# A change to a kernel

A Trainium2 kernel in raw Bass. Each change is traced through the code before it is run; then its result is given, and at the end why.

## The reference

~~~python
import numpy as np
import jax
import jax.numpy as jnp
def _softmax(x, axis=-1):
    return jax.nn.softmax(x, axis=axis)
def _gelu(x):
    return jax.nn.gelu(x, approximate=True)
def _silu(x):
    return jax.nn.silu(x)
def _sigmoid(x):
    return jax.nn.sigmoid(x)
def _layernorm(x, axis=-1, eps=1e-05):
    m = jnp.mean(x, axis=axis, keepdims=True)
    v = jnp.var(x, axis=axis, keepdims=True)
    return (x - m) / jnp.sqrt(v + eps)
def _scatter_add(tgt, idx, src, axis=0):
    return tgt.at[idx].add(src)
def _segment_sum(src, seg, n):
    return jax.ops.segment_sum(src, seg, n)
kernel_name = 'mk_prb_d1_jaxref_r4_0d889c'
def setup_inputs(seed: int=0):
    np.random.seed(seed)
    _w = jnp.asarray
    def _L0_attn_setup():
        import jax, jax.numpy as jnp
        import numpy as np
        B, S, E, H = (2, 512, 512, 16)
        NOPE, ROPE, VD = (128, 64, 128)
        QH = NOPE + ROPE
        LORA = 128
        ROPE_THETA = 10000.0
        EPS = 1e-06
        def _rope(xp, cos, sin):
            d2 = xp.shape[-1] // 2
            x1, x2 = (xp[..., :d2], xp[..., d2:])
            return jnp.concatenate([x1 * cos - x2 * sin, x2 * cos + x1 * sin], axis=-1)
        key = jax.random.key(seed)
        ks = jax.random.split(key, 5)
        sd = lambda n: 1.0 / np.sqrt(n)
        return {'x': jax.random.normal(ks[0], (B, S, E), jnp.float32), 'wq': jax.random.normal(ks[1], (E, H * QH), jnp.float32) * sd(E), 'wkv_a': jax.random.normal(ks[2], (E, LORA + ROPE), jnp.float32) * sd(E), 'wkv_b': jax.random.normal(ks[3], (LORA, H * (NOPE + VD)), jnp.float32) * sd(LORA), 'wo': jax.random.normal(ks[4], (H * VD, E), jnp.float32) * sd(H * VD), 'kv_norm_scale': jnp.ones((LORA,), jnp.float32)}
    _L0_attn_in = _L0_attn_setup()
    def _L0_ffn_setup():
        import math
        import jax, jax.numpy as jnp
        import numpy as np
        DIM = 512
        RANK = 8
        B, T = (4, 1024)
        def _orthogonal(key, n):
            a = jax.random.normal(key, (n, n), dtype=jnp.float32)
            q, r = jnp.linalg.qr(a)
            q = q * jnp.sign(jnp.diagonal(r))[None, :]
            return q
        key = jax.random.key(seed)
        kx, kf = jax.random.split(key)
        x = jax.random.normal(kx, (B, T, DIM), dtype=jnp.float32)
        fkeys = jax.random.split(kf, RANK)
        factors = jnp.stack([_orthogonal(fkeys[r], DIM) * (r + 1) ** (-0.5) for r in range(RANK)])
        bias = jnp.zeros((DIM,), dtype=jnp.float32)
        return {'x': x, 'factors': factors, 'bias': bias}
    _L0_ffn_in = _L0_ffn_setup()
    _d = {'L0_attn_x': _L0_attn_in['x'], 'L0_attn_wq': _L0_attn_in['wq'], 'L0_attn_wkv_a': _L0_attn_in['wkv_a'], 'L0_attn_wkv_b': _L0_attn_in['wkv_b'], 'L0_attn_wo': _L0_attn_in['wo'], 'L0_attn_kv_norm_scale': _L0_attn_in['kv_norm_scale'], 'L0_ffn_factors': _L0_ffn_in['factors'], 'L0_ffn_bias': _L0_ffn_in['bias']}
    _x0 = _d['L0_attn_x']
    _d['L0_attn_x'] = jax.random.normal(jax.random.fold_in(jax.random.key(seed), 1), (1, 2048, 512), dtype=_x0.dtype)
    del _x0
    return _d
def reference(L0_attn_x, L0_attn_wq, L0_attn_wkv_a, L0_attn_wkv_b, L0_attn_wo, L0_attn_kv_norm_scale, L0_ffn_factors, L0_ffn_bias):
    def _L0_attn_ref(x, wq, wkv_a, wkv_b, wo, kv_norm_scale):
        import jax, jax.numpy as jnp
        import numpy as np
        B, S, E, H = (2, 512, 512, 16)
        NOPE, ROPE, VD = (128, 64, 128)
        QH = NOPE + ROPE
        LORA = 128
        ROPE_THETA = 10000.0
        EPS = 1e-06
        def _rope(xp, cos, sin):
            d2 = xp.shape[-1] // 2
            x1, x2 = (xp[..., :d2], xp[..., d2:])
            return jnp.concatenate([x1 * cos - x2 * sin, x2 * cos + x1 * sin], axis=-1)
        b, s, _ = x.shape
        q = (x @ wq).reshape(b, s, H, QH).transpose(0, 2, 1, 3)
        q_nope, q_pe = (q[..., :NOPE], q[..., NOPE:])
        kva = x @ wkv_a
        ckv, k_pe = (kva[..., :LORA], kva[..., LORA:])
        ckv = ckv * jax.lax.rsqrt(jnp.mean(ckv * ckv, axis=-1, keepdims=True) + EPS)
        ckv = ckv * kv_norm_scale
        kv = (ckv @ wkv_b).reshape(b, s, H, NOPE + VD).transpose(0, 2, 1, 3)
        k_nope, v = (kv[..., :NOPE], kv[..., NOPE:])
        pos = jnp.arange(s, dtype=jnp.float32)
        inv = 1.0 / ROPE_THETA ** (jnp.arange(0, ROPE, 2, dtype=jnp.float32) / ROPE)
        ang = pos[:, None] * inv
        cos, sin = (jnp.cos(ang), jnp.sin(ang))
        q_pe = _rope(q_pe, cos, sin)
        k_pe = _rope(k_pe[:, None, :, :], cos, sin)
        qs = jnp.concatenate([q_nope, q_pe], axis=-1)
        ks_ = jnp.concatenate([k_nope, jnp.broadcast_to(k_pe, (b, H, s, ROPE))], axis=-1)
        scale = QH ** (-0.5)
        scores = jnp.einsum('bhqd,bhkd->bhqk', qs, ks_) * scale
        causal = jnp.tril(jnp.ones((s, s), dtype=bool))
        scores = jnp.where(causal, scores, jnp.finfo(scores.dtype).min)
        attn = jax.nn.softmax(scores, axis=-1)
        out = jnp.einsum('bhqk,bhkd->bhqd', attn, v)
        out = out.transpose(0, 2, 1, 3).reshape(b, s, H * VD)
        return out @ wo
    def _L0_ffn_ref(x, factors, bias):
        import math
        import jax, jax.numpy as jnp
        import numpy as np
        DIM = 512
        RANK = 8
        B, T = (4, 1024)
        def _orthogonal(key, n):
            a = jax.random.normal(key, (n, n), dtype=jnp.float32)
            q, r = jnp.linalg.qr(a)
            q = q * jnp.sign(jnp.diagonal(r))[None, :]
            return q
        rank = factors.shape[0]
        mixed = jnp.einsum('btd,rde->bte', x, factors)
        mixed = mixed / math.sqrt(rank) + bias
        return mixed
    x = L0_attn_x
    xn = _layernorm(x, axis=-1)
    x = x + _L0_attn_ref(xn, L0_attn_wq, L0_attn_wkv_a, L0_attn_wkv_b, L0_attn_wo, L0_attn_kv_norm_scale) + _L0_ffn_ref(xn, L0_ffn_factors, L0_ffn_bias)
    return x
_drawn_inputs = setup_inputs
def setup_inputs(seed=0):
    import zlib
    import numpy as np
    out = dict(_drawn_inputs(seed))
    spreads = {'L0_attn_kv_norm_scale': (1.0, 0.2), 'L0_ffn_bias': (0.0, 0.1)}
    factors = {}
    for name, (base, spread) in spreads.items():
        noise = np.random.default_rng([zlib.crc32(name.encode()), seed]).standard_normal(out[name].shape)
        drawn = base * np.exp(spread * noise) if base else spread * noise
        out[name] = jnp.asarray(drawn.astype(out[name].dtype))
    for name, factor in factors.items():
        out[name] = (out[name] * factor).astype(out[name].dtype)
    return out
~~~

## The kernel

This version passes the check below. Parts that the changes do not touch are left out, as marked.

~~~python
from contextlib import ExitStack
import numpy as np
import concourse.bass as bass
from concourse import mybir
F32, F32R = mybir.dt.float32, mybir.dt.float32r
F16, BF16 = mybir.dt.float16, mybir.dt.bfloat16
ALU = mybir.AluOpType
ACT = mybir.ActivationFunctionType
AX_X = mybir.AxisListType.X
P = 128
S, E, H = 2048, 512, 16
NOPE, ROPE, VD, LORA, RANK = 128, 64, 128, 128, 8
QH, HALF = NOPE + ROPE, ROPE // 2
CH = 512
NT, NC, KE, QT = S // P, S // CH, E // P, CH // P
SCALE = QH ** -0.5
FIRST = [sum(QT * (i + 1) for i in range(c)) for c in range(NC + 1)]
HT = FIRST[NC]
BT = 2 * HT
LAG, AHEAD = 2, 22
NB = H // 2
NEG = -1.0e30
HEADROOM = float(np.log(32.0)) / SCALE
PERIOD = {"tile": BT, "unit": 2 * NC, "head": 2}
def where(tile):
    h, s = divmod(tile, HT)
    c = max(c for c in range(NC) if FIRST[c] <= s)
    return h, c, s - FIRST[c], h * NC + c
class Silent:
    def then_inc(self, *a, **k):
        return self
    matmul = transpose = activation = tensor_copy = tensor_tensor = tensor_scalar = then_inc
    tensor_reduce = tensor_tensor_reduce = scalar_tensor_tensor = reciprocal = memset = then_inc
    bn_stats = bn_aggr = affine_select = dma_start = wait_ge = then_inc
class Counts:
    def __init__(self, sems):
        self.sems = sems
        self.at = {(part, s): {} for part in ("pre", "body", "last") for s in sems}
        self.total = {k: 0 for k in self.at}
        self.dry, self.part, self.it, self.seen, self.own = True, None, 0, {}, None
    def bias(self, s):
        return max(0, self.total["body", s] - self.total["pre", s])
    def begin(self, part, it):
        self.part, self.it, self.seen = part, it, {}
    def inc(self, ins, s, key, n=1):
        if self.dry:
            self.total[self.part, s] += n
            self.at[self.part, s][key] = self.total[self.part, s]
        ins.then_inc(self.sems[s], n)
    def wait(self, eng, s, key):
        if self.dry:
            return
        name, scope, index = key[:3]
        earlier = (name, scope, index + PERIOD[scope]) + tuple(key[3:])
        pre, body = self.total["pre", s], self.total["body", s]
        here = self.at[self.part, s]
        if self.part == "pre":
            if key not in here:
                raise KeyError((s, key))
            offset, done = self.bias(s), here[key]
        else:
            offset = self.bias(s) + pre
            if key in here:
                done = here[key]
            elif earlier in self.at["body", s]:
                done = self.at["body", s][earlier] - body
            else:
                raise KeyError((self.part, s, key))
        if self.seen.get(s, -10 ** 9) >= done:
            return
        self.seen[s] = done
        if self.part == "body":
            eng.wait_ge(self.sems[s], self.it * body + (offset + done))
            if self.own:
                eng.sem_inc(self.own, 1)
        else:
            eng.wait_ge(self.sems[s], offset + done + (body * (NB - 1) if self.part == "last" else 0))
    def wait_all(self, eng, part):
        for s in self.sems:
            n = self.bias(s) + self.total["pre", s]
            if part == "last":
                n += body_n(self, s)
            if n:
                eng.wait_ge(self.sems[s], n)
def body_n(counts, s):
    return counts.total["body", s] * (NB - 1) + counts.total["last", s]
def build(nc, x, wq, wkv_a, wkv_b, wo, kvs, factors, bias, rope_t, rope_n, out):
    ctx = ExitStack()
    with ctx:
        def sb(name, shape, dt):
            return ctx.enter_context(nc.sbuf_tensor(name, shape, dt))
# ... lines 92 to 98 left out
        vL = sb("vL", [P, NT, LORA], F16)
        acc = sb("acc", [P, NT, E], F32)
# ... lines 101 to 113 left out
        esum = sb("esum", [P, 2, CH], F32)
        oH = sb("oH", [P, CH], F32R)
        oL = sb("oL", [P, CH], F32R)
        junk = sb("junk", [P, CH], BF16)
        gmax = sb("gmax", [P, NC, QT * NC], F32)
        rmax = sb("rmax", [P, 2, QT], F32)
        rden = sb("rden", [P, QT], F32)
        ident = sb("ident", [P, P], F32)
        identr = sb("identr", [P, P], F32R)
# ... lines 123 to 129 left out
        mv = sb("mv", [P, NT, 2], F32)
        rstd = sb("rstd", [P, 2, NT], F32)
        ssq = sb("ssq", [P, 3, NT], F32)
        ps = ctx.enter_context(nc.psum_tensor("ps", [P, 8, CH], F32))
        SB, GB, OB, MB = 0, 2, 4, 6
# ... lines 135 to 146 left out
        stash = nc.dram_tensor("rope_stash", [NC, 2, P, CH], F32).ap()
# ... lines 148 to 153 left out
        sems = {n: ctx.enter_context(nc.semaphore("s_" + n)) for n in names}
        cn = Counts(sems)
        idle = {w: ctx.enter_context(nc.semaphore("idle_" + w)) for w in ("dve", "sp")}
        wait, inc = cn.wait, cn.inc
        misc = {"n": 0}
        def f(ap):
            return ap.bitcast(F32)
        def three(e, o, a, b, first=True, last=True):
            e.matmul(o, a[0], b[0], start=first, stop=False)
            e.matmul(o, a[0], b[1], start=False, stop=False)
            return e.matmul(o, a[1], b[0], start=False, stop=last)
        def bank(e, who, key, previous):
            n = misc["n"]
            misc["n"] += 1
            if who == "pe" and previous[n % 2] is not None:
                wait(e, "free", previous[n % 2])
            previous[n % 2] = key
            return ps[:, MB + n % 2, :]
        prev = {"v": [None, None]}
        def split(e, who, key, src, hi, lo):
            if who == "act":
                wait(e, "M", key)
                inc(e.activation(hi, src, ACT.Copy), "hi", key)
            if who == "dve":
                wait(e, "hi", key)
                inc(e.tensor_tensor(lo, src, f(hi), ALU.subtract), "free", key)
        def constants(e, who):
            k = ("const", "unit", 0)
            if who == "pool":
# ... lines 183 to 187 left out
                inc(e.memset(ident[:, :], 0.0), "pool", ("zero", "unit", 0))
                wait(e, "pool", ("zero", "unit", 0))
                e.affine_select(out=ident[:, :], in_=ident[:, :], compare_op=ALU.not_equal, fill=1.0,
                                base=0, pattern=[[-1, P]], channel_multiplier=1)
# ... lines 192 to 199 left out
                inc(e.tensor_copy(upper[:, :], umask), "free", k)
        def first_loads(e, who):
            k = ("ld", "unit", 0)
            if who == "sp":
# ... lines 204 to 207 left out
                for c in range(1, NC):
# ... lines 209 to 212 left out
                    if c == 1:
                        e.dma_start(ropen[:, :, :, :], rope_n).then_inc(sems["d_c"], 16)
                        e.dma_start(scl[:, :], kvs.rearrange("(p a) -> p a", a=1)).then_inc(sems["d_c"], 16)
                        cn_add("d_c", k, 32)
                        inc(e.dma_start(biasb, bias.rearrange("(a n) -> a n", a=1).broadcast_to([P, E])
                                        ), "d_c", k, 16)
        def cn_add(s, key, n):
            if cn.dry:
                cn.total[cn.part, s] += n
                cn.at[cn.part, s][key] = cn.total[cn.part, s]
        def split_wa(e, who):
            k = ("wa", "unit", 0)
            if who == "act":
                wait(e, "d_w", ("ld", "unit", 0))
                inc(e.activation(wa[0], wa_f, ACT.Copy), "hi", k)
            if who == "dve":
                wait(e, "hi", k)
                inc(e.tensor_tensor(wa[1], wa_f, f(wa[0]), ALU.subtract), "free", k)
        def norm_stats(e, who, c):
            ts = slice(QT * c, QT * c + QT)
            if who == "dve":
# ... lines 234 to 238 left out
                for t in range(QT * c, QT * c + QT):
                    ins = e.bn_aggr(mv[:, t, :], stats[:, t, :])
                inc(ins, "free", ("var", "unit", c))
                wait(e, "hi", ("sd", "unit", c))
                inc(e.reciprocal(rstd[:, 1, ts], rstd[:, 0, ts]), "free", ("rstd", "unit", c))
            if who == "act":
                wait(e, "pool", ("const", "unit", 0))
                wait(e, "free", ("var", "unit", c))
                inc(e.activation(rstd[:, 0, ts], mv[:, ts, 1], ACT.Sqrt, bias=eps[:, 0:1]), "hi",
                    ("sd", "unit", c))
        def transpose_x(e, who, t):
            k = ("xt", "unit", t)
            b = bank(e, who, k, prev["v"])
            xn = esum[:, t % 2, :]
            if who == "dve":
                wait(e, "free", ("rstd", "unit", t // QT))
                if t >= 2:
                    wait(e, "M", ("xt", "unit", t - 2))
                inc(e.tensor_scalar(xn, acc[:, t, :], mv[:, t, 0:1], rstd[:, 1, t:t + 1],
                                    ALU.subtract, ALU.mult), "free", ("xn", "unit", t))
            if who == "pe":
                wait(e, "pool", ("const", "unit", 0))
                wait(e, "free", ("xn", "unit", t))
                for k4 in range(KE):
                    ins = e.transpose(b[:, k4 * P:(k4 + 1) * P], xn[:, k4 * P:(k4 + 1) * P], ident[:, :])
                inc(ins, "M", k)
            if who == "pool":
                wait(e, "d_c", ("ld", "unit", 0))
                wait(e, "free", ("xn", "unit", t))
                inc(e.tensor_tensor(acc[:, t, :], acc[:, t, :], biasb, ALU.add), "pool",
                    ("bias", "unit", t))
            cols = slice(t * P, t * P + P)
            split(e, who, k, b.rearrange("p (k n) -> p k n", k=KE), xTh[:, :, cols], xTl[:, :, cols])
        def latent(e, who, p2):
            k = ("kva", "unit", p2)
            b = bank(e, who, k, prev["v"])[:, 0:2 * QH].rearrange("p (t n) -> p t n", t=2)
# ... lines 275 to 313 left out
                inc(e.tensor_tensor(ktmp[:, 1, :, :], lo, sin, ALU.mult), "free", k)
                wait(e, "free", k)
                e.tensor_tensor(r1, r1, ktmp[:, 0, :, :], ALU.subtract)
                inc(e.tensor_tensor(r2, r2, ktmp[:, 1, :, :], ALU.add), "free", ("rope", "unit", p2))
                wait(e, "free", ("rope", "unit", p2))
                inc(e.tensor_copy(kk[:, :, LORA + ROPE:2 * P], kk[:, :, LORA:LORA + ROPE]), "free",
                    ("kk", "unit", p2))
# ... lines 321 to 368 left out
        def split_ff(e, who):
            for k4 in range(KE):
                k = ("ff", "unit", k4)
                if who == "act":
                    wait(e, "pool", ("fac", "unit", RANK * KE - KE + k4))
                    inc(e.activation(ff[0][:, k4, :], fsum[k4], ACT.Copy), "hi", k)
                if who == "dve":
                    wait(e, "hi", k)
                    inc(e.tensor_tensor(ff[1][:, k4, :], fsum[k4], f(ff[0][:, k4, :]), ALU.subtract),
                        "free", k)
# ... lines 379 to 394 left out
        def head0():
            return cn.it * 2
# ... lines 397 to 415 left out
        def load_kv(e, who, h, first=False):
            if who == "sp":
                if first:
                    wait(e, "free", ("rope", "unit", NT // 2 - 1))
                else:
                    wait(e, "M", ("wvt", "head", h - 1))
                inc(e.dma_start(wkv[:, :], wkv_b[:, bass.ds((head0() + h) * 2 * P, 2 * P)]), "d_wkv",
                    ("wkv", "head", h), 16)
            if who == "dve":
                wait(e, "d_c", ("ld", "unit", 0)) if cn.part == "pre" else None
                wait(e, "d_wkv", ("wkv", "head", h))
                inc(e.tensor_scalar(wkv[:, :], wkv[:, :], scl[:, 0:1], None, ALU.mult), "free",
                    ("kvs", "head", h))
        def wq_transpose(e, who, h):
            k = ("tq", "head", h)
            b = bank(e, who, k, prev["v"])
            if who == "pe":
                wait(e, "d_wst", ("wq", "head", h))
                for k4 in range(KE):
                    ins = e.transpose(b[:, k4 * P:(k4 + 1) * P], wst[:, k4, :], ident[:, :])
                inc(ins, "M", k)
            if who == "act" and not (cn.part == "pre"):
                wait(e, "M", ("wvo", "head", h - 1))
            split(e, who, k, b.rearrange("p (k n) -> p k n", k=KE), wX[0][:, :, :], wX[1][:, :, :])
        def wk_transpose(e, who, h):
            k = ("tk", "head", h)
            b = bank(e, who, k, prev["v"])[:, 0:P]
            if who == "pe":
                wait(e, "free", ("kvs", "head", h))
                inc(e.transpose(b, wkv[:, 0:P], ident[:, :]), "M", k)
            split(e, who, k, b, wKT[0][:, :], wKT[1][:, :])
        def w_abs(e, who, h):
            k = ("wabs", "head", h)
            b = bank(e, who, k, prev["v"])
            if who == "pe":
                wait(e, "free", ("tq", "head", h))
                wait(e, "free", ("tk", "head", h))
                for k4 in range(KE):
                    ins = three(e, b[:, k4 * P:(k4 + 1) * P], [w[:, k4, :] for w in wX],
                                [w[:, :] for w in wKT])
                inc(ins, "M", k)
            split(e, who, k, b.rearrange("p (k n) -> p k n", k=KE), wAbs[0][:, :, :], wAbs[1][:, :, :])
        def w_pe(e, who, h):
            k = ("pew", "head", h)
            if who == "act":
                wait(e, "d_wst", ("wpe", "head", h))
                if cn.part != "pre":
                    wait(e, "M", ("pe", "unit", (h - 2) * NC + NC - 1))
                inc(e.activation(wPe[0][:, :, :], wst[:, :, :], ACT.Copy), "hi", k)
            if who == "dve":
                wait(e, "hi", k)
                inc(e.tensor_tensor(wPe[1][:, :, :], wst[:, :, :], f(wPe[0][:, :, :]), ALU.subtract),
                    "free", k)
        def wv_transpose(e, who, h):
            k = ("wvt", "head", h)
            b = bank(e, who, k, prev["v"])[:, 0:P]
            if who == "pe":
                wait(e, "free", ("kvs", "head", h))
                inc(e.transpose(b, wkv[:, P:2 * P], ident[:, :]), "M", k)
            split(e, who, k, b, wVT[0][:, :], wVT[1][:, :])
        def w_o(e, who, h):
            k = ("wos", "head", h)
            if who == "act":
                wait(e, "d_wst", ("wo", "head", h))
                wait(e, "M", ("wabs", "head", h) if cn.part == "pre" else ("wabs", "head", h))
                inc(e.activation(wX[0][:, :, :], wst[:, :, :], ACT.Copy), "hi", k)
            if who == "dve":
                wait(e, "hi", k)
                inc(e.tensor_tensor(wX[1][:, :, :], wst[:, :, :], f(wX[0][:, :, :]), ALU.subtract),
                    "free", k)
        def w_vo(e, who, h):
            k = ("wvo", "head", h)
            b = bank(e, who, k, prev["v"])
            if who == "pe":
                wait(e, "free", ("wos", "head", h))
                ins = three(e, b, [w[:, :] for w in wVT], [w[:, :, :].rearrange("p k n -> p (k n)") for w in wX])
                inc(ins, "M", k)
            split(e, who, k, b, wVo[0][:, :], wVo[1][:, :])
# ... lines 494 to 507 left out
        def last_tile(u):
            h, c = divmod(u, NC)
            return ("s", "tile", h * HT + FIRST[c + 1] - 1)
        def load_table(e, who, u, *after):
            if who == "sp":
                for a in after:
                    wait(e, *a)
                c = u % NC
                inc(e.dma_start(tab[:, :, :], rope_t[:, :, c * CH:(c + 1) * CH]), "d_tab",
                    ("tab", "unit", u), 16)
# ... lines 518 to 534 left out
                inc(e.tensor_tensor(sin[ROPE:P, :], b[0:ROPE, :], sin[ROPE:P, :], ALU.mult), "free", k)
# ... lines 536 to 551 left out
        def fill(e, u, lohi, b):
            c = u % NC
            lo, hi = lohi
            for half in range(2):
                src = slice((2 * half + b) * HALF, (2 * half + b + 1) * HALF)
                dst = half * HALF
                e.dma_start(f(q[dst:dst + HALF, c, 2, :]), hi[src, :]).then_inc(sems[f"d_q{c}"], 16)
                e.dma_start(f(q[dst:dst + HALF, c, 3, :]), hi[src, :]).then_inc(sems[f"d_q{c}"], 16)
                cn_add(f"d_q{c}", None, 32)
                inc(e.dma_start(f(q[ROPE + dst:ROPE + dst + HALF, c, 2, :]), lo[src, :]), f"d_q{c}",
                    ("qr", "unit", u), 16)
        def q_rope_second(e, who, u):
            if who == "sp":
                wait(e, "d_stash", ("pe", "unit", u - NC))
                wait(e, "S", last_tile(u - NC))
                fill(e, u, [stash[u % NC, i] for i in range(2)], 1)
        def group(e, who, g):
# ... lines 569 to 575 left out
            if who == "pe":
                if not (cn.part == "pre" and g < 2):
                    wait(e, "max", ("g", "tile", g - 2))
                if j == 0:
                    wait(e, "free", ("q", "unit", u))
                e.matmul(b, q[:, c, 0, qs], kTh[:, ks], start=True, stop=False)
                if j == 0:
                    wait(e, f"d_q{c}", ("qr", "unit", u))
                inc(e.matmul(b, q[0:ROPE, c, 2, qs], kR4[0:ROPE, ks], start=False, stop=True), "G", k)
            if who == "dve":
                if not (cn.part == "pre" and g < 1):
                    wait(e, "max", ("g", "tile", g - 1))
                wait(e, "G", k)
                if kg < c:
# ... lines 590 to 592 left out
                        e.sem_inc(idle["dve"], 1)
                    inc(e.tensor_tensor_reduce(out=junk[:, 0:n], in0=b, in1=cmask[:, CH - n:CH], scale=1.0,
                                               scalar=NEG, op0=ALU.add, op1=ALU.max, accum_out=m), "max", k)
        def max_row(e, who, u):
            h, c = divmod(u, NC)
            k = ("mT", "unit", u)
            b = bank(e, who, k, prev["v"])[0:QT, 0:P]
            gm = gmax[:, u % NC, :].rearrange("p (t g) -> p t g", t=QT)[:, :, 0:c + 1]
            if who == "dve":
                wait(e, "max", ("g", "tile", h * HT + FIRST[c + 1] - 1))
                inc(e.tensor_reduce(rmax[:, 0, :], gm, AX_X, ALU.max), "free", ("rm", "unit", u))
                wait(e, "free", ("rm", "unit", u))
                inc(e.tensor_scalar(rmax[:, 1, :], rmax[:, 0, :], -1.0, HEADROOM, ALU.mult, ALU.add),
                    "free", ("nm", "unit", u))
                wait(e, "M", k)
                qq = q[ROPE:ROPE + QT, c, 3, :].rearrange("p (t n) -> p t n", t=QT)
                inc(e.tensor_tensor(qq, b.unsqueeze(1).broadcast_to([QT, QT, P]),
                                    ident[0:QT, 0:QT].unsqueeze(2).broadcast_to([QT, QT, P]), ALU.mult),
                    "free", k)
            if who == "pe":
                wait(e, "free", ("nm", "unit", u))
                inc(e.transpose(b, rmax[:, 1, :], ident[:, :]), "M", k)
        def scores(e, who, T):
            h, c, j, u = where(T)
            k = ("s", "tile", T)
            n0 = max(0, j - QT * c) * P
            b = ps[:, SB + T % 2, n0:CH]
            ks = slice(j * P, j * P + P)
            x2, x4 = T % 2, T % 4
            if who == "pe":
                if not (cn.part == "pre" and T < 2):
                    wait(e, "exp", ("s", "tile", T - 2))
                if j == 0:
                    wait(e, "free", ("mT", "unit", u))
                three(e, b, [kTh[:, ks], kTl[:, ks]], [q[:, c, 0, n0:], q[:, c, 1, n0:]], True, False)
                if j >= QT * c:
                    e.matmul(ps[:, SB + T % 2, n0:n0 + P], identr[:, :], upper[:, :], start=False, stop=False)
                e.matmul(b, kR4[:, ks], q[:, c, 2, n0:], start=False, stop=False)
                inc(e.matmul(b, kR5[0:ROPE + QT, ks], q[0:ROPE + QT, c, 3, n0:], start=False, stop=True),
                    "S", k)
            if who == "act":
                if not (cn.part == "pre" and T < 2):
                    wait(e, "sum", ("s", "tile", T - 2))
                    wait(e, "Pl", ("s", "tile", T - 2))
                wait(e, "S", k)
                inc(e.activation(ex[:, x2, n0:], b, ACT.Exp, scale=SCALE), "exp", k)
                if not (cn.part == "pre" and T < 4):
                    wait(e, "PV", ("s", "tile", T - 4))
                wait(e, "exp", k)
                inc(e.activation(pH[:, x4, n0:], ex[:, x2, n0:], ACT.Copy), "Ph", k)
            if who == "pool":
                wait(e, "Ph", k)
                inc(e.tensor_tensor(pL[:, x4, n0:], ex[:, x2, n0:], pH[:, x4, n0:], ALU.subtract), "Pl", k)
# ... lines 646 to 653 left out
                    inc(e.tensor_copy(es, ex[:, T % 2, n0:]), "sum", k)
                else:
                    wait(e, "sum", ("s", "tile", T - 1))
                    inc(e.tensor_tensor(es, es, ex[:, T % 2, n0:], ALU.add), "sum", k)
        def values(e, who, T):
            h, c, j, u = where(T)
            n0 = max(0, j - QT * c) * P
            if who == "pe":
                k = ("s", "tile", T)
                if j == 0:
                    wait(e, "free", ("o", "unit", u - 2))
                wait(e, "Pl", k)
                inc(three(e, ps[:, OB + u % 2, n0:], [vH[:, j, :], vL[:, j, :]],
                          [pH[:, T % 4, n0:], pL[:, T % 4, n0:]], j == 0, j == QT * (c + 1) - 1), "PV", k)
# ... lines 668 to 677 left out
                inc(e.tensor_tensor(oL[:, :], b, f(oH[:, :]), ALU.subtract), "free", k)
        def denominators(e, who, u):
# ... lines 680 to 683 left out
                wait(e, "sum", ("s", "tile", h * HT + FIRST[c + 1] - 1))
# ... lines 685 to 688 left out
            if who == "dve":
                wait(e, "M", k)
                wait(e, "free", ("o", "unit", u))
                inc(e.reciprocal(rden[:, :], b), "free", k)
        def head_output(e, who, u, t):
            h, c = divmod(u, NC)
            k = ("out", "unit", u, t)
# ... lines 696 to 710 left out
        def prologue():
            yield constants,
            yield first_loads,
            yield split_wa,
            for c in range(NC):
                yield norm_stats, c
                for t in range(QT * c, QT * c + QT):
                    yield transpose_x, t
                    for i in range(2 * t, 2 * t + 2):
                        yield factor, i
                for p2 in range(2 * c, 2 * c + 2):
                    yield latent, p2
                for p2 in range(2 * c, 2 * c + 2):
                    yield keys, p2
            yield split_ff,
            yield load, "q", 0, ("pool", ("bias", "unit", NT - 1))
            yield load_kv, 0, True
            for t in range(NT):
                yield ffn, t
            yield wq_transpose, 0
            yield load, "pe", 0, ("M", ("tq", "head", 0))
            yield wk_transpose, 0
            yield w_abs, 0
            yield w_pe, 0
            yield load, "o", 0, ("free", ("pew", "head", 0))
            yield load_table, 0, ("M", ("kT", "unit", NT // 2 - 1)), ("pool", ("vL", "unit", NT // 2 - 1))
            for c in range(NC):
                yield q_latent, c
                yield q_rope, c
                yield load_table, c + 1 if c < NC - 1 else 2 * NC, (f"d_q{c}", ("qr", "unit", c))
            yield w_o, 0
            yield wv_transpose, 0
            yield load, "q", 1, ("free", ("wos", "head", 0))
            yield load_kv, 1
            for g in range(AHEAD):
                yield group, g
                for u in range(2):
                    if g == FIRST[u + 1]:
                        yield max_row, u
            for T in range(LAG):
                yield scores, T
            yield row_sum, 0
        def slots(last):
            for T in range(BT):
                h, c, j, u = where(T)
                s = T % HT
                more = not last or h == 0
                yield values, T
                if not last or T + LAG < BT:
                    yield scores, T + LAG
                if not last or T + AHEAD < BT:
                    yield group, T + AHEAD
                if not last or T + 1 < BT:
                    yield row_sum, T + 1
                for uu in range(2, 2 * NC + 2):
                    hh, cc = divmod(uu, NC)
                    if hh * HT + FIRST[cc + 1] == T + AHEAD and not (last and uu >= 2 * NC):
                        yield max_row, uu
                if j == QT * (c + 1) - 1:
                    yield read_output, u
                if s == 0:
                    yield w_vo, h
                if more:
                    if s == 1:
                        yield wq_transpose, h + 1
                        if h == 1:
                            yield load, "pe", 2, ("M", ("tq", "head", 2))
                        else:
                            yield load, "o", 1, ("M", ("tq", "head", 1))
                    if s == 2:
                        yield wk_transpose, h + 1
                        yield w_abs, h + 1
                    if s == 4 and h == 1:
                        yield w_pe, 2
                        yield load, "o", 2, ("free", ("pew", "head", 2))
                    for cc, at in enumerate((6, 12, 24, 38)):
                        if s == at:
                            uu = (h + 1) * NC + cc
                            yield q_latent, uu
                            if h == 1:
                                yield q_rope, uu
                                yield load_table, uu + 1 if cc < NC - 1 else 4 * NC, \
                                    (f"d_q{cc}", ("qr", "unit", uu))
                            else:
                                yield q_rope_second, uu
                    if s == 30:
                        yield w_o, h + 1
                        yield wv_transpose, h + 1
                        if not last:
                            yield load, "q", h + 2, ("free", ("wos", "head", h + 1))
                            yield load_kv, h + 2
                if j == QT * (c + 1) - 1:
                    yield denominators, u
                    for t in range(QT):
                        yield head_output, u, t
        parts = {"pre": list(prologue()), "body": list(slots(False)), "last": list(slots(True))}
        whos = ("pe", "act", "dve", "pool", "sp")
        def run(e, who, part, it):
            cn.begin(part, it)
            misc["n"] = {"pre": 0, "body": start["body"], "last": start["last"]}[part]
            prev["v"] = {"pre": [None, None], "body": tail["body"], "last": tail["last"]}[part][:]
            for step, *args in parts[part]:
                step(e, who, *args)
        start, tail = {"body": 0, "last": 0}, {"body": [None, None], "last": [None, None]}
        for part in ("pre", "body", "last"):
            for who in whos:
                run(Silent(), who, part, 0)
            used = misc["n"]
            if part == "pre":
                start["body"] = used % 2
            if part == "body":
                assert (used - start["body"]) % 2 == 0
                start["last"] = start["body"]
                past = [(k[0], k[1], k[2] - PERIOD[k[1]]) + tuple(k[3:]) for k in prev["v"]]
                tail["body"] = tail["last"] = past
        cn.dry = False
        block = ctx.enter_context(nc.Block())
        owner = {"pe": "S G PV M", "act": "exp hi Ph", "dve": "sum max free", "pool": "Pl pool",
                 "sp": " ".join(n for n in names if n.startswith("d_"))}
        def whole(e, who):
            cn.own = idle["sp"] if who == "sp" else None
            for s in owner[who].split():
                if cn.bias(s):
                    e.sem_inc(sems[s], cn.bias(s))
            run(e, who, "pre", 0)
            cn.wait_all(e, "pre")
            with e.Fori(0, NB - 1) as it:
                run(e, who, "body", it)
            run(e, who, "last", NB - 1)
        @block.tensor
        def _(e):
            whole(e, "pe")
        @block.scalar
        def _(e):
            whole(e, "act")
        @block.vector
        def _(e):
            whole(e, "dve")
        @block.gpsimd
        def _(e):
            whole(e, "pool")
        @block.sync
        def _(e):
            whole(e, "sp")
            cn.wait_all(e, "last")
def rope_tables():
    inv = (1.0 / np.float32(10000.0) ** (np.arange(0, ROPE, 2, dtype=np.float32) / np.float32(ROPE)))
    ang = (np.arange(S, dtype=np.float32)[:, None] * inv.astype(np.float32)).astype(np.float32)
    cos, sin = np.cos(ang), np.sin(ang)
    by_row = np.empty((P, 2, S), np.float32)
    by_row[:, 0] = np.tile(cos.T, (4, 1))
    by_row[:, 1] = np.concatenate([-sin.T, -sin.T, sin.T, sin.T])
    by_pos = np.stack([cos, sin], 1).reshape(NT, P, 2, HALF).transpose(1, 0, 2, 3)
    return by_row, np.ascontiguousarray(by_pos)
def kernel(L0_attn_x, L0_attn_wq, L0_attn_wkv_a, L0_attn_wkv_b, L0_attn_wo, L0_attn_kv_norm_scale,
# ... lines 866 to 875 left out
    ins = [nc.dram_tensor(n + "_in", a.shape, F32, kind="ExternalInput").ap() for n, a in arrays.items()]
    out = nc.dram_tensor("layer_out", (S, E), F32, kind="ExternalOutput").ap()
# ... lines 878 to 881 left out
~~~

## The check

Each version is built for the chip and then run in the instruction-level simulator with its race detector on. The run must end, and the outputs must be finite and agree with the reference within bounds. A version can fail by a data race, a semaphore race, a deadlock, NaN or inf, wrong values, a read of memory that it has not written, or a refusal by the build. The simulator fills memory that was never written with NaN and refuses most reads of bytes that still belong to an earlier tile.

## Change 1, to the kernel above

~~~diff
--- before.py
+++ after.py
@@ -17,7 +17,7 @@
 FIRST = [sum(QT * (i + 1) for i in range(c)) for c in range(NC + 1)]
 HT = FIRST[NC]
 BT = 2 * HT
-LAG, AHEAD = 2, 22
+LAG, AHEAD = 3, 22
 NB = H // 2
 NEG = -1.0e30
 HEADROOM = float(np.log(32.0)) / SCALE
@@ -116,7 +116,7 @@
         oL = sb("oL", [P, CH], F32R)
         junk = sb("junk", [P, CH], BF16)
         gmax = sb("gmax", [P, NC, QT * NC], F32)
-        rmax = sb("rmax", [P, 2, QT], F32)
+        rmax = sb("rmax", [P, 2, 2, QT], F32)
         rden = sb("rden", [P, QT], F32)
         ident = sb("ident", [P, P], F32)
         identr = sb("identr", [P, P], F32R)
@@ -239,23 +239,27 @@
                 for t in range(QT * c, QT * c + QT):
                     ins = e.bn_aggr(mv[:, t, :], stats[:, t, :])
                 inc(ins, "free", ("var", "unit", c))
-                wait(e, "hi", ("sd", "unit", c))
-                inc(e.reciprocal(rstd[:, 1, ts], rstd[:, 0, ts]), "free", ("rstd", "unit", c))
             if who == "act":
                 wait(e, "pool", ("const", "unit", 0))
                 wait(e, "free", ("var", "unit", c))
                 inc(e.activation(rstd[:, 0, ts], mv[:, ts, 1], ACT.Sqrt, bias=eps[:, 0:1]), "hi",
                     ("sd", "unit", c))
+        def norm_scale(e, who, c):
+            ts = slice(QT * c, QT * c + QT)
+            if who == "dve":
+                wait(e, "hi", ("sd", "unit", c))
+                inc(e.reciprocal(rstd[:, 1, ts], rstd[:, 0, ts]), "free", ("rstd", "unit", c))
+        def normalize(e, who, t):
+            if who == "dve":
+                wait(e, "free", ("rstd", "unit", t // QT))
+                if t >= 2:
+                    wait(e, "M", ("xt", "unit", t - 2))
+                inc(e.tensor_scalar(esum[:, t % 2, :], acc[:, t, :], mv[:, t, 0:1], rstd[:, 1, t:t + 1],
+                                    ALU.subtract, ALU.mult), "free", ("xn", "unit", t))
         def transpose_x(e, who, t):
             k = ("xt", "unit", t)
             b = bank(e, who, k, prev["v"])
             xn = esum[:, t % 2, :]
-            if who == "dve":
-                wait(e, "free", ("rstd", "unit", t // QT))
-                if t >= 2:
-                    wait(e, "M", ("xt", "unit", t - 2))
-                inc(e.tensor_scalar(xn, acc[:, t, :], mv[:, t, 0:1], rstd[:, 1, t:t + 1],
-                                    ALU.subtract, ALU.mult), "free", ("xn", "unit", t))
             if who == "pe":
                 wait(e, "pool", ("const", "unit", 0))
                 wait(e, "free", ("xn", "unit", t))
@@ -421,8 +425,10 @@
                     wait(e, "M", ("wvt", "head", h - 1))
                 inc(e.dma_start(wkv[:, :], wkv_b[:, bass.ds((head0() + h) * 2 * P, 2 * P)]), "d_wkv",
                     ("wkv", "head", h), 16)
-            if who == "dve":
-                wait(e, "d_c", ("ld", "unit", 0)) if cn.part == "pre" else None
+        def scale_kv(e, who, h):
+            if who == "dve":
+                if cn.part == "pre":
+                    wait(e, "d_c", ("ld", "unit", 0))
                 wait(e, "d_wkv", ("wkv", "head", h))
                 inc(e.tensor_scalar(wkv[:, :], wkv[:, :], scl[:, 0:1], None, ALU.mult), "free",
                     ("kvs", "head", h))
@@ -593,17 +599,20 @@
                         e.sem_inc(idle["dve"], 1)
                     inc(e.tensor_tensor_reduce(out=junk[:, 0:n], in0=b, in1=cmask[:, CH - n:CH], scale=1.0,
                                                scalar=NEG, op0=ALU.add, op1=ALU.max, accum_out=m), "max", k)
+        def max_column(e, who, u):
+            h, c = divmod(u, NC)
+            gm = gmax[:, u % NC, :].rearrange("p (t g) -> p t g", t=QT)[:, :, 0:c + 1]
+            if who == "dve":
+                wait(e, "max", ("g", "tile", h * HT + FIRST[c + 1] - 1))
+                inc(e.tensor_reduce(rmax[:, u % 2, 0, :], gm, AX_X, ALU.max), "free", ("rm", "unit", u))
+                wait(e, "free", ("rm", "unit", u))
+                inc(e.tensor_scalar(rmax[:, u % 2, 1, :], rmax[:, u % 2, 0, :], -1.0, HEADROOM, ALU.mult, ALU.add),
+                    "free", ("nm", "unit", u))
         def max_row(e, who, u):
             h, c = divmod(u, NC)
             k = ("mT", "unit", u)
             b = bank(e, who, k, prev["v"])[0:QT, 0:P]
-            gm = gmax[:, u % NC, :].rearrange("p (t g) -> p t g", t=QT)[:, :, 0:c + 1]
-            if who == "dve":
-                wait(e, "max", ("g", "tile", h * HT + FIRST[c + 1] - 1))
-                inc(e.tensor_reduce(rmax[:, 0, :], gm, AX_X, ALU.max), "free", ("rm", "unit", u))
-                wait(e, "free", ("rm", "unit", u))
-                inc(e.tensor_scalar(rmax[:, 1, :], rmax[:, 0, :], -1.0, HEADROOM, ALU.mult, ALU.add),
-                    "free", ("nm", "unit", u))
+            if who == "dve":
                 wait(e, "M", k)
                 qq = q[ROPE:ROPE + QT, c, 3, :].rearrange("p (t n) -> p t n", t=QT)
                 inc(e.tensor_tensor(qq, b.unsqueeze(1).broadcast_to([QT, QT, P]),
@@ -611,7 +620,7 @@
                     "free", k)
             if who == "pe":
                 wait(e, "free", ("nm", "unit", u))
-                inc(e.transpose(b, rmax[:, 1, :], ident[:, :]), "M", k)
+                inc(e.transpose(b, rmax[:, u % 2, 1, :], ident[:, :]), "M", k)
         def scores(e, who, T):
             h, c, j, u = where(T)
             k = ("s", "tile", T)
@@ -712,45 +721,79 @@
             yield constants,
             yield first_loads,
             yield split_wa,
-            for c in range(NC):
-                yield norm_stats, c
-                for t in range(QT * c, QT * c + QT):
+            yield norm_stats, 0
+            yield norm_scale, 0
+            yield normalize, 0
+            facs = iter(range(RANK * KE))
+            for t in range(NT + 4):
+                if t < NT:
+                    if t % QT == 1 and t // QT + 1 < NC:
+                        yield norm_stats, t // QT + 1
+                    if t % QT == 3 and t // QT + 1 < NC:
+                        yield norm_scale, t // QT + 1
+                    if t + 1 < NT:
+                        yield normalize, t + 1
                     yield transpose_x, t
-                    for i in range(2 * t, 2 * t + 2):
+                    for _, i in zip(range(3), facs):
                         yield factor, i
-                for p2 in range(2 * c, 2 * c + 2):
-                    yield latent, p2
-                for p2 in range(2 * c, 2 * c + 2):
-                    yield keys, p2
-            yield split_ff,
+                if t % 2 == 1 and 3 <= t:
+                    if t // 2 - 1 < NT // 2:
+                        yield "pe act", latent, t // 2 - 1
+                    if t == 3:
+                        continue
+                if t % 2 == 0 and t >= 4:
+                    if t // 2 - 2 < NT // 2:
+                        yield "dve", latent, t // 2 - 2
+                        yield keys, t // 2 - 2
             yield load, "q", 0, ("pool", ("bias", "unit", NT - 1))
             yield load_kv, 0, True
-            for t in range(NT):
-                yield ffn, t
+            yield load_table, 0, ("M", ("kT", "unit", NT // 2 - 1)), ("pool", ("vL", "unit", NT // 2 - 1))
+            yield split_ff,
+            yield scale_kv, 0
             yield wq_transpose, 0
             yield load, "pe", 0, ("M", ("tq", "head", 0))
             yield wk_transpose, 0
+            yield ffn, 0
             yield w_abs, 0
+            yield ffn, 1
             yield w_pe, 0
             yield load, "o", 0, ("free", ("pew", "head", 0))
-            yield load_table, 0, ("M", ("kT", "unit", NT // 2 - 1)), ("pool", ("vL", "unit", NT // 2 - 1))
             for c in range(NC):
-                yield q_latent, c
                 yield q_rope, c
                 yield load_table, c + 1 if c < NC - 1 else 2 * NC, (f"d_q{c}", ("qr", "unit", c))
-            yield w_o, 0
-            yield wv_transpose, 0
-            yield load, "q", 1, ("free", ("wos", "head", 0))
-            yield load_kv, 1
-            for g in range(AHEAD):
+                yield q_latent, c
+                if c == 0:
+                    for t in range(2, 9):
+                        yield ffn, t
+                    yield w_o, 0
+                if c == 1:
+                    for t in range(9, NT):
+                        yield ffn, t
+                    yield wv_transpose, 0
+                    yield load, "q", 1, ("free", ("wos", "head", 0))
+                    yield load_kv, 1
+                if c == 2:
+                    for g in range(FIRST[2]):
+                        yield group, g
+                    for u in range(2):
+                        yield max_column, u
+            for g in range(FIRST[2], AHEAD):
                 yield group, g
-                for u in range(2):
-                    if g == FIRST[u + 1]:
+                if g == FIRST[2] + 1:
+                    for u in range(2):
                         yield max_row, u
             for T in range(LAG):
                 yield scores, T
-            yield row_sum, 0
+                if T:
+                    yield row_sum, T - 1
         def slots(last):
+            late = []
+            def task(step, *args):
+                if sum(isinstance(x[0], str) for x in late) >= 2:
+                    yield from late
+                    late.clear()
+                late.append(("act dve pool sp", step, *args))
+                yield ("pe", step, *args)
             for T in range(BT):
                 h, c, j, u = where(T)
                 s = T % HT
@@ -760,57 +803,74 @@
                     yield scores, T + LAG
                 if not last or T + AHEAD < BT:
                     yield group, T + AHEAD
-                if not last or T + 1 < BT:
-                    yield row_sum, T + 1
+                if not last or T + LAG - 1 < BT:
+                    yield row_sum, T + LAG - 1
+                yield from late
+                late.clear()
                 for uu in range(2, 2 * NC + 2):
                     hh, cc = divmod(uu, NC)
-                    if hh * HT + FIRST[cc + 1] == T + AHEAD and not (last and uu >= 2 * NC):
-                        yield max_row, uu
+                    if not (last and uu >= 2 * NC):
+                        if hh * HT + FIRST[cc + 1] == T + AHEAD:
+                            yield max_column, uu
+                        if hh * HT + FIRST[cc + 1] == T + AHEAD - 1:
+                            yield from task(max_row, uu)
                 if j == QT * (c + 1) - 1:
                     yield read_output, u
-                if s == 0:
-                    yield w_vo, h
+                if T >= QT:
+                    before = where(T - 1)[3] if j == 0 else where(T - j - 1)[3] if j < QT else None
+                    if j == 0:
+                        yield from task(denominators, before)
+                    if 1 <= j <= 2:
+                        for t in range(2 * j - 2, 2 * j):
+                            yield from task(head_output, before, t)
+                if s == 3:
+                    yield from task(w_vo, h)
                 if more:
-                    if s == 1:
-                        yield wq_transpose, h + 1
+                    if s == 4:
+                        yield scale_kv, h + 1
+                        yield from task(wq_transpose, h + 1)
                         if h == 1:
                             yield load, "pe", 2, ("M", ("tq", "head", 2))
                         else:
                             yield load, "o", 1, ("M", ("tq", "head", 1))
-                    if s == 2:
-                        yield wk_transpose, h + 1
-                        yield w_abs, h + 1
-                    if s == 4 and h == 1:
+                    if s == 5:
+                        yield from task(wk_transpose, h + 1)
+                    if s == 7:
+                        yield from task(w_abs, h + 1)
+                    if s == 7 and h == 1:
                         yield w_pe, 2
                         yield load, "o", 2, ("free", ("pew", "head", 2))
-                    for cc, at in enumerate((6, 12, 24, 38)):
+                    for cc, (at, at_rope) in enumerate(((9, 11), (14, 16), (24, 26), (37, 34))):
+                        uu = (h + 1) * NC + cc
+                        if s == at_rope and h == 1:
+                            yield from task(q_rope, uu)
+                            late.append((load_table, uu + 1 if cc < NC - 1 else 4 * NC,
+                                         (f"d_q{cc}", ("qr", "unit", uu))))
                         if s == at:
-                            uu = (h + 1) * NC + cc
-                            yield q_latent, uu
-                            if h == 1:
-                                yield q_rope, uu
-                                yield load_table, uu + 1 if cc < NC - 1 else 4 * NC, \
-                                    (f"d_q{cc}", ("qr", "unit", uu))
-                            else:
+                            yield from task(q_latent, uu)
+                            if h == 0:
                                 yield q_rope_second, uu
                     if s == 30:
                         yield w_o, h + 1
-                        yield wv_transpose, h + 1
+                        yield from task(wv_transpose, h + 1)
                         if not last:
                             yield load, "q", h + 2, ("free", ("wos", "head", h + 1))
                             yield load_kv, h + 2
-                if j == QT * (c + 1) - 1:
-                    yield denominators, u
-                    for t in range(QT):
-                        yield head_output, u, t
-        parts = {"pre": list(prologue()), "body": list(slots(False)), "last": list(slots(True))}
+            yield from late
+            yield denominators, u
+            for t in range(QT):
+                yield head_output, u, t
         whos = ("pe", "act", "dve", "pool", "sp")
+        parts = {"pre": prologue(), "body": slots(False), "last": slots(True)}
+        parts = {part: [(x[0].split(), *x[1:]) if isinstance(x[0], str) else (whos, *x) for x in steps]
+                 for part, steps in parts.items()}
         def run(e, who, part, it):
             cn.begin(part, it)
             misc["n"] = {"pre": 0, "body": start["body"], "last": start["last"]}[part]
             prev["v"] = {"pre": [None, None], "body": tail["body"], "last": tail["last"]}[part][:]
-            for step, *args in parts[part]:
-                step(e, who, *args)
+            for whom, step, *args in parts[part]:
+                if who in whom:
+                    step(e, who, *args)
         start, tail = {"body": 0, "last": 0}, {"body": [None, None], "last": [None, None]}
         for part in ("pre", "body", "last"):
             for who in whos:
~~~

### Trace

1. Hunks in order.
- `LAG` 2 → 3: the distance of `scores` ahead of `values`; touches PSUM banks SB+T%2, `ex`, `pH`, `pL`.
- `rmax` gains a second copy, 64 more bytes per partition per unit pair at most.
- `norm_stats` loses its reciprocal to `norm_scale`; `transpose_x` loses its tensor_scalar to `normalize`; buffers `rstd`, `esum`, semaphores `hi`, `M`, `free`.
- `load_kv` loses its scaling to `scale_kv`.
- `max_row` loses its reduction to `max_column`, indexed `u % 2`.
- The prologue is reordered; `latent` is issued at one place for "pe act" and another for "dve".
- `slots` gains `late`/`task`, which delay the non-PE half of a step; denominators and head outputs move one slot on.
- `parts` carries the engines of each step, and `run` skips steps not meant for `who`.

2. `LAG` 3. In slot T the PE issues values T, then scores T+3. Scores T+3 on PE waits `exp` of T+1, whose bank it reuses. ACT for tile T+3 waits `sum` and `Pl` of T+1 and `PV` of T-1. The row sum of T+1 is issued in slot T-1 (`row_sum, T + LAG - 1`), and values T-1 in slot T-1. Could the four `pH` copies be too few? Tile T+3 reuses the copy of T-1, and PV T-1 precedes it in PE order. The prologue issues scores 0, 1, 2 and sums 0, 1; slot 0 starts with sum 2. Nothing is skipped, and no cycle arises.

3. `rmax`. Unit u writes copy u%2, and PE reads `rmax[:, u % 2, 1, :]` after `free` ("nm", u). In the prologue columns 0 and 1 are both made before rows 0 and 1, which need two copies. Unit 2 rewrites copy 0 in slot 2 (24 = T+22). The DVE has by then waited `M` of mT 0 in `max_row`, so PE has finished reading. Closed by `wait(e, "M", k)`.

4. `norm_scale`/`normalize`. For t=3: `norm_scale` 1 comes before `normalize` 4, which waits `free` ("rstd", 1). `normalize` 4 writes esum copy 0 after `M` ("xt", 2). The pool's bias add on acc[t] waits "xn" t, so it follows the read. `normalize` 15 is issued at t=14. Every tile 0..15 gets one. Closed.

5. `scale_kv`. Head 0: load, then scaling with `d_c` and `d_wkv` waits. Body: load of h+2 at s=30, scaling at s=4 of the next head, before `wq_transpose` and the transposes that wait "kvs". At the first body slot head 1's load stands in the prologue. The key "wkv" is found through `earlier`, as head 3 in the body's own table. Closed.

6. Bank numbering. `bank` does `n = misc["n"]; misc["n"] += 1` and returns `ps[:, MB + n % 2, :]`. `run` resets `misc["n"]` for each engine, so an engine finds its bank only from its own sequence of calls. All engines touching a bank must call `bank` in the same order. Question: does every split step keep that order?

7. In `slots`, `task` yields the PE half at once and queues the other half. The queue is flushed in its order, so the other engines meet tasks in PE's order provided no bank step bypasses it. The printed bank users (max_row, wq/wk/wv_transpose, w_abs, w_vo) all go through `task`. Denominators, head_output, q_latent and q_rope do too; at the end `yield from late` precedes the direct ones. `q_rope_second`, `w_o`, `w_pe` and the loads call no bank. The order is kept in the body.

8. In the prologue, `latent` calls `bank(e, who, k, prev["v"])` unconditionally. `transpose_x` does so too. Run t=0..4 by hand, leaving aside `factor`, whose lines are left out but which is issued to all engines alike.
- t=0..3: xt 0..3 take n=0..3 on PE, ACT and DVE.
- t=3, odd: `yield "pe act", latent, 0`. PE and ACT take n=4, bank 6. DVE takes none.
- t=4: `yield transpose_x, 4` comes first. PE and ACT have n=5, bank 7. DVE has n=4, bank 6.
- t=4, even: `yield "dve", latent, 0`. DVE takes n=5, bank 7, whereas PE wrote kva 0 in bank 6.
Could `factor` restore the match? At t=3 its calls come before the latent step. At t=4 they come after xt 4 for everyone, so before xt 4 PE has made exactly one call more than DVE, whatever `factor` does. The parities differ.

9. What DVE computes for xt 4. `split` gives ACT `e.activation(hi, src, ACT.Copy)` from the right bank. DVE does `e.tensor_tensor(lo, src, f(hi), ALU.subtract)` with src in the other bank. `xTl[:, :, 512:640]` becomes the kva 0 values (384 columns) and old transposed data (the last 128), minus xTh. The residual should be a rounding error, but is of order one. The effective x^T for tile 4 is then hi + lo = foreign numbers.

10. Middle and end. After DVE's latent 0 both counts agree, and `keys` 0 is issued to all. The swap recurs with each pair: latent 1 against xt 6, up to latent 5 against xt 14. At t=15 latent 6 is issued to PE, and t=16 has no transpose, so latents 6 and 7 are aligned. Tiles 4, 6, 8, 10, 12, 14 are damaged. Their `xTl` feeds the projections in split products, and DVE's part of latent 0..5, partly left out, takes its `b` from the wrong bank.

11. Does a race come first? DVE's read of bank 6 for xt 4 waits `hi` xt 4, which follows `M` xt 4; PE's kva 0 write is earlier in program order, and the Trainium skill's TensorE page has matmuls complete in program order. PE's next write of that bank waits `free` ("kva", 0), which DVE increments later in its queue. DVE's latent 0 reads bank 7 after PE finished xt 4. The next PE write of bank 7 waits only `free` ("xt", 4), but PE also meets the higher `free` counts of kva 0 first if `keys` 0 takes a bank; its lines are left out. So a race is possible but not shown.

12. Does it hang? PE latent 0 waits `free` xt 2, and xt 4 waits xt 3. DVE at xt 4 needs `hi` xt 4, which ACT issues after its part of latent 0. If that part waited on a DVE increment of latent 0, a cycle would arise. Those ACT lines are left out; no cycle can be claimed.

13. NaN or unwritten memory? Bank 6 has been fully written by xt 0 and xt 2 (512 columns), so DVE reads finite stale data. The parity for the body comes from `sp`, which skips the eight latents; eight is even, so `start["body"]` stays right.

14. Ranking. Certain on every schedule: DVE subtracts from the wrong PSUM bank for six tiles, giving finite but wrong residuals. Less likely: a race on a bank in `latent`, or a cycle in its unseen ACT lines. The forecast is that the run ends and the comparison with the reference fails.

Verdict before the run: it gives wrong values (chance of passing: 4 in 100).

### Result

The version gave wrong values.

~~~text
output 0 (1, 2048, 512): relative error 4.522e-01 (under 2e-2 is asked for); farthest at (0, 1901, 223): 1.7546157836914062 for -2.833963632583618
~~~

## Trying a fix

Step 8 found it, and step 9 its effect: on DVE `transpose_x` 4 overtakes `latent` 0, so their banks swap; hence 4.522e-01 against 2e-2. Row 1901 is in undamaged tile 14's successor-free last keys' reach, tile 14 itself. DVE must call `bank` in PE's order.

~~~diff
--- before.py
+++ after.py
@@ -727,4 +727,6 @@
             facs = iter(range(RANK * KE))
             for t in range(NT + 4):
+                if t % 2 == 0 and 4 <= t < NT + 4:
+                    yield "dve", latent, t // 2 - 2
                 if t < NT:
                     if t % QT == 1 and t // QT + 1 < NC:
@@ -744,5 +746,4 @@
                 if t % 2 == 0 and t >= 4:
                     if t // 2 - 2 < NT // 2:
-                        yield "dve", latent, t // 2 - 2
                         yield keys, t // 2 - 2
             yield load, "q", 0, ("pool", ("bias", "unit", NT - 1))
~~~

DVE's half of each `latent` still follows PE's by a step, but now precedes the next `transpose_x`, so all three engines number banks alike; t = 4 to 18 yields pairs 0 to 7 once. PE's `latent` precedes that transpose, so DVE's earlier wait should not close a cycle. The left-out lines of `latent`, whose `free` counts move ahead of those of `xt`, and a fault hidden by the wrong values remain the risks. Chance of passing: 87 in 100.

The patched version passed the check.

The pass confirms the swapped order of DVE's `bank` calls as the fault; the patched version was not run on a chip. The cause's "undamaged tile 14's successor-free last keys' reach" is false: step 10 lists tile 14 (rows 1792 to 1919) as damaged. The patch cures the fault, but of the split of `latent` only the form is left. The try's "still follows PE's by a step" is wrong: DVE's half is now the very next entry after the one for "pe act", with no other step between them. The rest of the change stays. The patch gives up DVE's lead: `normalize` t + 1 and the subtraction of `transpose_x` t now queue behind that half.

## Why change 1 failed

The deciding rule comes from the code: each engine takes its bank from its own count of `bank` calls, so every engine that touches these banks has to reach each key with the same count modulo 2; making the calls in one order ensures that. Before the change, each step was issued to all engines at one place, which kept the counts equal. A chip would execute the same wrong addresses and be harmed; not run.

The trace in hindsight. The trace's forecast was right. Steps 8 to 10 decided it, and the six tiles recount correctly.

Step 1, "64 more bytes": `rmax` grows from 32 to 64 bytes per partition, so by 32, half of the bound that the step gives. Step 1, "head outputs move one slot on": only denominators do; head outputs come two and three slots after the unit's last tile, at j = 1 and 2. Unit 7 is the exception: its denominators and head outputs are yielded directly after the last slot of the part.

Step 11, "if `keys` 0 takes a bank": after xt 4 the next PE bank call, whoever makes it, has n one higher and finds `("kva", "unit", 0)` as previous, so it waits for kva 0 either way.

Step 12's doubt was tied to the left-out lines of `latent`; the result reports wrong values, with no race or hang reported first.

To carry over. When a step is issued to different engines at different places, check that any buffer chosen from a per-engine running counter still resolves to the same bank for the same key on each engine, by counting calls between the split halves.
